# A change to a kernel

A Trainium2 kernel in Tile. Each change is traced through the code before it is run; then its result is given, and at the end why.

## The inputs

From the reference program:

~~~python
kernel_name = 'mk_adj_preln_d2_adj_512_a450c2'
def setup_inputs(seed: int = 0):
    np.random.seed(seed)
    _w = jnp.asarray
    def _rec_inputs():
        import jax
        import jax.numpy as jnp
        _gk = jax.random.key(seed)
        x = -0.0002928 + 1 * jax.random.normal(jax.random.fold_in(_gk, 1), (128, 128, 512), jnp.float32)
        _a = jax.random.bernoulli(jax.random.fold_in(_gk, 2), 0.03125, (128, 128, 128))
        _a = jnp.logical_or(_a, jnp.swapaxes(_a, -1, -2))
        _a = jnp.logical_or(_a, jnp.eye(128, dtype=bool))
        _af = _a.astype(jnp.float32)
        _af = _af * jax.random.uniform(jax.random.fold_in(_gk, 3), (128, 128, 128), jnp.float32, 0.05, 1)
        adj = _af
        _nm = jnp.ones((128, 128), dtype=bool)
        nodemask = jnp.where(_nm, 1.0, 0.0).astype(jnp.float32)
        return x, adj, nodemask
    x, adj, nodemask = _rec_inputs()
    def _L0_gnn_setup():
        import jax, jax.numpy as jnp
        import numpy as np
        B, N, DIN, DOUT, K = (4, 2048, 512, 512, 3)
        key = jax.random.key(seed)
        ks = jax.random.split(key, 8)
        X = jax.random.normal(ks[0], (B, N, DIN), dtype=jnp.float32)
        A = jax.random.uniform(ks[1], (B, N, N), dtype=jnp.float32)
        Wv = jax.random.normal(ks[2], (DIN, DOUT), dtype=jnp.float32) * 0.02
        bv = jax.random.normal(ks[3], (DOUT,), dtype=jnp.float32) * 0.02
        aw = jax.random.normal(ks[4], (2 * DOUT, 1), dtype=jnp.float32) * 0.05
        ab = jax.random.normal(ks[5], (1,), dtype=jnp.float32) * 0.05
        Wk = jax.random.normal(ks[6], (K, DIN, DOUT), dtype=jnp.float32) * 0.02
        bk = jax.random.normal(ks[7], (K, DOUT), dtype=jnp.float32) * 0.02
        return {'X': X, 'A': A, 'Wv': Wv, 'bv': bv, 'aw': aw, 'ab': ab, 'Wk': Wk, 'bk': bk}
    _L0_gnn_all = _L0_gnn_setup()
    _L0_gnn_in = {k: v for k, v in _L0_gnn_all.items() if k in ('Wv', 'bv', 'aw', 'ab', 'Wk', 'bk', )}
    del _L0_gnn_all
    def _L1_gnn_setup():
        import jax, jax.numpy as jnp
        import numpy as np
        B, N, IN_DIM, ATT_DIM = (2, 8192, 512, 512)
        key = jax.random.key(seed)
        k1, k2, k3, k4 = jax.random.split(key, 4)
        X = jax.random.normal(k1, (B, N, IN_DIM), dtype=jnp.float32)
        adj = jax.random.uniform(k2, (B, N, N), dtype=jnp.float32)
        mask = jnp.ones((B, N), dtype=jnp.float32)
        Wqk = jax.random.normal(k3, (IN_DIM, 2 * ATT_DIM), dtype=jnp.float32) / np.sqrt(IN_DIM)
        Wv = jax.random.normal(k4, (IN_DIM, IN_DIM), dtype=jnp.float32) / np.sqrt(IN_DIM)
        return {'X': X, 'adj': adj, 'mask': mask, 'Wqk': Wqk, 'Wv': Wv}
    _L1_gnn_all = _L1_gnn_setup()
    _L1_gnn_in = {k: v for k, v in _L1_gnn_all.items() if k in ('Wqk', 'Wv', )}
    del _L1_gnn_all
    return {
        "x": x,
        "adj": adj,
        "nodemask": nodemask,
        "L0_gnn_Wv": _L0_gnn_in["Wv"],
        "L0_gnn_bv": _L0_gnn_in["bv"],
        "L0_gnn_aw": _L0_gnn_in["aw"],
        "L0_gnn_ab": _L0_gnn_in["ab"],
        "L0_gnn_Wk": _L0_gnn_in["Wk"],
        "L0_gnn_bk": _L0_gnn_in["bk"],
        "L1_gnn_Wqk": _L1_gnn_in["Wqk"],
        "L1_gnn_Wv": _L1_gnn_in["Wv"],
    }
~~~

## The kernel

This version passes the check below.

~~~python
from contextlib import ExitStack
import concourse.bass as bass
import concourse.tile as tile
from concourse import mybir
from concourse.masks import make_identity
from concourse._compat import with_exitstack
FP = mybir.dt.float32
AF = mybir.ActivationFunctionType
OP = mybir.AluOpType
AX = mybir.AxisListType
@with_exitstack
def kernel_body(
    ctx: ExitStack,
    tc: tile.TileContext,
    x: bass.AP,
    adj: bass.AP,
    nodemask: bass.AP,
    wv0: bass.AP,
    bv0: bass.AP,
    aw: bass.AP,
    ab: bass.AP,
    wk: bass.AP,
    bk: bass.AP,
    wqk: bass.AP,
    wv1: bass.AP,
    out: bass.AP,
):
    nc = tc.nc
    B, N, D = x.shape
    K = wk.shape[0]
    P = 128
    DC = D // P
    HC = DC // 2
    HD = D // 2
    G = 2
    S32 = 32
    Q = P // S32
    NP = B // G
    EPS = 1e-5
    W2 = HD + 1
    assert N == P and B <= P and B % G == 0 and D == 4 * P and K == 3
    const = ctx.enter_context(tc.tile_pool(name="const", bufs=1))
    loads = ctx.enter_context(tc.tile_pool(name="loads", bufs=3))
    front = ctx.enter_context(tc.tile_pool(name="front", bufs=2))
    small = ctx.enter_context(tc.tile_pool(name="small", bufs=3))
    psum = ctx.enter_context(tc.tile_pool(name="psum", bufs=1, space=bass.MemoryType.PSUM))
    dram = ctx.enter_context(tc.tile_pool(name="dram", bufs=3, space=bass.MemoryType.DRAM))
    setup_ctx = ExitStack()
    setup = setup_ctx.enter_context(tc.tile_pool(name="setup", bufs=1))
    late, done = {}, {}
    a1, b1, c1, e1, a2, b2, c2, e2 = (psum.tile([P, D], FP, name=n) for n in
                                      ("a1", "b1", "c1", "e1", "a2", "b2", "c2", "e2"))
    set1, set2 = (a1, b1, c1, e1), (a2, b2, c2, e2)
    def bcast(ap, offset, n):
        return bass.AP(tensor=ap.tensor, offset=ap.offset + offset, ap=[[0, P], [1, n]])
    xg, ag, agb = {}, {}, {}
    def load_x(p):
        xg[p] = loads.tile([P, G, D], FP, name="xg")
        nc.sync.dma_start(xg[p], x[p * G:(p + 1) * G].rearrange("b n d -> n b d"))
    def load_adj(p):
        s = slice(p * G, (p + 1) * G)
        ag[p] = loads.tile([P, G, N], FP, name="ag")
        nc.sync.dma_start(ag[p], adj[s].rearrange("b n m -> n b m"))
        agb[p] = loads.tile([P, G, Q, S32], FP, name="agb", bufs=2)
        v = adj[s].rearrange("g (q b) (c i) -> c b (g q) i", b=S32, i=S32)
        for c in range(Q):
            nc.gpsimd.dma_start(agb[p][c * S32:(c + 1) * S32].rearrange("p g q i -> p (g q) i"), v[c])
    nc.scalar.preload_act_table_set("natural_log_exp_and_others")
    r2 = const.tile([P, DC, 2, W2], FP, name="r2")
    t2 = const.tile([P, 4, HC, W2], FP, name="t2")
    r10 = const.tile([P, DC, 2, 2, HD], FP, name="r10")
    t10 = const.tile([P, 4, HC, 2 * HD], FP, name="t10")
    rl = const.tile([P, DC, 2, 2, HD], FP, name="rl")
    tl = const.tile([P, 4, HC, 2 * HD], FP, name="tl")
    wqk_sb = tl.rearrange("p t c o -> p (t c o)").rearrange("p (c o) -> p c o", c=DC)
    wv0_sb = t10[:, :2].rearrange("p t c o -> p (t c) o")
    wqt = setup.tile([P, DC, Q, DC, S32], FP, name="wqt")
    wkt = setup.tile([P, DC, D], FP, name="wkt")
    aw_bc = setup.tile([P, 2, D], FP, name="aw_bc")
    awr = t10[0:1, 2].rearrange("p c o -> p (c o)")
    bkr = t10[:K, 3, 0]
    nm = setup.tile([B, N], FP, name="nm")
    ab_bc = setup.tile([P, 1], FP, name="ab_bc")
    awc = setup.tile([P, 2, DC], FP, name="awc")
    bvc = setup.tile([P, DC], FP, name="bvc")
    load_x(0)
    for c in range(DC):
        nc.sync.dma_start(wqk_sb[:, c, :], wqk[c * P:(c + 1) * P])
    nc.scalar.dma_start(awr, aw.rearrange("n o -> o n"))
    nc.gpsimd.dma_start(bvc, bv0.rearrange("(p c) -> p c", c=DC))
    nc.gpsimd.dma_start(awc, aw.rearrange("(a p c) o -> p a (c o)", a=2, c=DC))
    nc.gpsimd.dma_start(ab_bc, bcast(ab, 0, 1))
    nc.gpsimd.dma_start(nm, nodemask)
    nc.gpsimd.dma_start(bkr, bk)
    ident = const.tile([P, P], FP, name="ident")
    make_identity(nc, ident)
    eps = const.tile([P, 1], FP, name="eps")
    nc.vector.memset(eps, EPS)
    ones = const.tile([P, P], FP, name="ones")
    nc.vector.memset(ones, 1.0)
    bias_a = const.tile([P, 2, HD], FP, name="bias_a")
    bias_e = const.tile([P, 2, HD], FP, name="bias_e")
    nc.gpsimd.memset(bias_a[:, 0], 0.0)
    nc.gpsimd.memset(bias_e[:, 0], 0.0)
    def rows(dst, w):
        for c in range(DC):
            nc.sync.dma_start(dst[c * S32:(c + 1) * S32],
                              w[c * P:(c + 1) * P].rearrange("(f a) o -> a f o", a=S32))
    def rows_by_halves(dst, w):
        for nh in range(2):
            rows(dst[:, :, nh], w[:, nh * HD:(nh + 1) * HD])
    rows(wv0_sb, wv0)
    rows_by_halves(r2[:, :, :, :HD], wk[2])
    load_x(1)
    for k in range(2):
        rows_by_halves(r10[:, :, :, k, :], wk[1 - k])
    def spread(dst, col):
        nc.tensor.transpose(dst, col.to_broadcast([P, P]), ident)
    def combine(r, t):
        nc.vector.tensor_sub(t[0], r[0, 1], r[0, 0])
        nc.vector.tensor_sub(t[1], r[1, 1], t[0])
        nc.vector.tensor_sub(t[2], r[1, 1], r[0, 1])
        done["right"] = nc.vector.tensor_sub(t[3], r[1, 0], t[1]).ins
        return dict(zip((5, 6, 7, 4, 1, 2, 3), t + [r[0, 0], r[1, 0], r[1, 1]]))
    def halves(r):
        blocks = {(kh, nh): r[:, kh * HC:(kh + 1) * HC, nh] for kh in range(2) for nh in range(2)}
        return {at: b.rearrange("p c k o -> p c (k o)") if len(b.shape) == 4 else b
                for at, b in blocks.items()}
    cz = const.tile([P, 1], FP, name="cz")
    maskT = const.tile([P, B], FP, name="maskT")
    wscale = const.tile([P, B], FP, name="wscale")
    def attention_columns():
        for a, bank in enumerate((b2, c2)):
            nc.tensor.matmul(bank, ones[0:1, :], awr[:, a * D:(a + 1) * D], start=True, stop=True)
            nc.scalar.copy(aw_bc[:, a, :], bank)
        for f in range(DC):
            for a in range(2):
                junk = front.tile([P, D], FP, name="junk", bufs=1)
                nc.vector.scalar_tensor_tensor(junk, wv0_sb[:, f], 1.0, aw_bc[:, a, :], op0=OP.mult,
                                               op1=OP.mult, accum_out=r2[:, f, a, HD:W2])
    def attention_constant():
        ccol = small.tile([P, 2], FP, name="ccol", bufs=1)
        for a in range(2):
            nc.vector.scalar_tensor_tensor(awc[:, a], awc[:, a], 1.0, bvc, op0=OP.mult,
                                           op1=OP.mult, accum_out=ccol[:, a:a + 1])
        for a in range(2):
            nc.tensor.matmul(e2[:, 0:1], ones, ccol[:, a:a + 1], start=(a == 0), stop=(a == 1))
        nc.vector.tensor_add(cz, e2[:, 0:1], ab_bc)
    def masks():
        nc.tensor.transpose(a2[:, :B], nm, ident[:B, :B])
        nc.scalar.copy(maskT, a2[:, :B])
        nc.scalar.activation(wscale, maskT, AF.Copy, scale=float(D) ** -0.5)
    def bias():
        nc.tensor.matmul(b2, ones[:K, :], bkr, start=True, stop=True)
        nc.scalar.copy(bias_a[:, 1], b2[:, :HD])
        nc.vector.tensor_sub(bias_e[:, 1], b2[:, HD:], bias_a[:, 1])
    def weights_transposed():
        banks = [a2, e2, a1, b1, c1, e1]
        for c in range(DC):
            for a in range(2):
                bank = banks[(c * 2 + a) % len(banks)]
                pt = bank.rearrange("p (o i) -> p o i", o=DC)
                for o in range(DC):
                    at = a * D + o * P
                    nc.tensor.transpose(pt[:, o, :], wqk_sb[:, c, at:at + P], ident)
                if a:
                    nc.scalar.copy(wkt[:, :, c * P:(c + 1) * P], pt)
                else:
                    nc.scalar.copy(wqt[:, :, :, c, :], pt.rearrange("p o (f a) -> p o f a", f=Q))
    def score_matrix(f):
        bank = set1[f]
        for o in range(DC):
            nc.tensor.matmul(bank, wqt[:, o, f].rearrange("p c a -> p (c a)"), wkt[:, o],
                             start=(o == 0), stop=(o == DC - 1))
        nc.scalar.copy(rl[:, f, :, 0, :], bank.rearrange("p (h o) -> p h o", h=2))
    def norm_relu(src, name, pool, permuted=False, bufs=1):
        mv = small.tile([P, G, 2], FP, name="mv")
        for j in range(G):
            st = small.tile([P, 6], FP, name="st")
            nc.vector.bn_stats(st, src[:, j, :])
            nc.vector.bn_aggr(mv[:, j, :], st)
        mean, var = mv[:, :, 0], mv[:, :, 1]
        r = small.tile([P, 6, G], FP, name="r")
        nc.scalar.activation(r[:, 0], var, AF.Ln, bias=eps)
        nc.scalar.activation(r[:, 1], r[:, 0], AF.Exp, scale=-0.5)
        nc.vector.tensor_mul(r[:, 2], r[:, 1], r[:, 1])
        nc.vector.scalar_tensor_tensor(r[:, 3], var, EPS, r[:, 2], op0=OP.add, op1=OP.mult)
        nc.vector.tensor_scalar(r[:, 4], r[:, 3], -0.5, 1.5, op0=OP.mult, op1=OP.add)
        rs = small.tile([P, 2, G], FP, name="rs")
        nc.vector.tensor_mul(rs[:, 0], r[:, 1], r[:, 4])
        nc.vector.scalar_tensor_tensor(rs[:, 1], mean, -1.0, rs[:, 0], op0=OP.mult, op1=OP.mult)
        h = pool.tile([P, G, D], FP, name=name, bufs=bufs)
        for j in range(G):
            to, at = h[:, j, :], src[:, j, :]
            if permuted:
                to, at = unpermuted(to), at.rearrange("p (c f a) -> p c f a", c=DC, f=Q)
            nc.scalar.activation(to, at, AF.Relu, bias=rs[:, 1, j:j + 1], scale=rs[:, 0, j:j + 1])
        return h
    def unpermuted(h):
        return h.rearrange("p (f c a) -> p c f a", c=DC, f=Q)
    wcols = [const.tile([P, S32], FP, name=f"wcol{i}") for i in range(3)]
    for t in wcols:
        nc.gpsimd.memset(t, 0.0)
    HV, LEFT, Y2, PZ, T, TT, AT, X1, H2, LEFT2 = ({} for _ in range(10))
    def by_blocks(h):
        hd = dram.tile([G, P, D], FP, name="hd")
        nc.sync.dma_start(hd.rearrange("g n d -> n g d"), h)
        hv = front.tile([P, G, Q, P], FP, name="hv")
        v = hd.rearrange("g (q b) (c i) -> c b (g q) i", b=S32, i=P)
        for c in range(DC):
            at = hv[c * S32:(c + 1) * S32].rearrange("p g q i -> p (g q) i")
            done["hv"] = nc.sync.dma_start(at, v[c]).ins
        return hv
    def transposed(hv, dst):
        for j in range(G):
            nc.vector.transpose(dst[:, j].rearrange("p f (n b) -> p f n b", n=Q),
                                hv[:, j].rearrange("p n (f a) -> p f n a", f=Q))
    def transposed_by_pe(h, dst, banks):
        for j in range(G):
            pt = banks[j].rearrange("p (f n) -> p f n", f=Q)
            for f in range(Q):
                nc.tensor.transpose(pt[:, f, :], h[:, j, f * P:(f + 1) * P], ident)
            (nc.vector.tensor_copy if j else nc.scalar.copy)(dst[:, j], pt)
    def left_sums(hT, pool, name, bufs):
        blocks = {(j, kh): hT[:, j, kh * HC:(kh + 1) * HC].rearrange("p c n -> p (c n)")
                  for j in range(G) for kh in range(2)}
        s = pool.tile([P, 4, HC * N], FP, name=name, bufs=bufs)
        nc.vector.tensor_add(s[:, 0], blocks[1, 0], blocks[1, 1])
        nc.vector.tensor_sub(s[:, 1], s[:, 0], blocks[0, 0])
        nc.vector.tensor_sub(s[:, 2], blocks[0, 0], blocks[1, 0])
        done["left"] = nc.vector.tensor_sub(s[:, 3], blocks[0, 1], s[:, 1]).ins
        return dict(zip((5, 6, 7, 3, 1, 2, 4), [s[:, i] for i in range(4)] +
                        [blocks[0, 0], blocks[0, 1], blocks[1, 1]]))
    def strassen(banks, left, right, s, first, ends, steps={}):
        w = right[1].shape[-1]
        a, b, c, e = (t[:, :w] for t in banks)
        def product(bank, i, start=False):
            for k in range(HC):
                nc.tensor.matmul(bank, left[i][:, k * P:(k + 1) * P], right[i][:, k],
                                 start=(start and k == 0), stop=(k == HC - 1),
                                 skip_group_check=True)
            if i in steps:
                steps[i]()
        product(a, 1, first)
        nc.scalar.copy(b, a)
        product(e, 5, first)
        nc.scalar.copy(s[:, 0], e)
        product(b, 6)
        nc.scalar.copy(c, b)
        product(a, 2)
        ends[0, 0](a)
        product(c, 7)
        nc.scalar.copy(s[:, 1], c)
        ends[1, 1](e, s[:, 1])
        product(b, 3)
        ends[0, 1](b, s[:, 0])
        product(c, 4)
        ends[1, 0](c)
    def norm0(p):
        h = norm_relu(xg[p], "h", front)
        HV[p] = by_blocks(h)
    def begin(p):
        hT = front.tile([P, G, DC, N], FP, name="x")
        transposed(HV.pop(p), hT)
        LEFT[p] = left_sums(hT, front, "sx", 2)
    def y2(p):
        y = Y2[p] = front.tile([P, G, 2, W2], FP, name="y2")
        s = front.tile([P, 2, W2], FP, name="s2", bufs=1)
        strassen(set2, LEFT[p], right2, s, True, {
            (0, 0): lambda a: nc.scalar.copy(y[:, 0, 0], a),
            (1, 1): lambda e, t: nc.vector.tensor_add(y[:, 1, 1], e, t),
            (0, 1): lambda b, t: nc.vector.tensor_add(y[:, 0, 1], b, t),
            (1, 0): lambda c: nc.scalar.copy(y[:, 1, 0], c)})
        if p > 1:
            t = small.tile([P, G, S32], FP, name="pzt", bufs=1)
            nc.vector.transpose(t, y[:, :, 0, W2 - S32:])
            d = dram.tile([G, Q, S32], FP, name="pzd")
            nc.gpsimd.dma_start(d.rearrange("g q b -> q g b"), t[S32 - 1::S32])
            PZ[p] = front.tile([P, G, N], FP, name="pz", bufs=1)
            nc.gpsimd.dma_start(PZ[p].rearrange("p g n -> p (g n)"), bcast(d, 0, G * N))
        else:
            PZ[p] = a2[:, :G * N].rearrange("p (g n) -> p g n", g=G)
            for j in range(G):
                spread(PZ[p][:, j, :], y[:, j, 0, HD:])
    def attention(p, room):
        a, y, pz = ag.pop(p), Y2[p], PZ.pop(p)
        z = room.rearrange("p (g n) -> p g n", g=G)
        for j in range(G):
            nc.vector.tensor_scalar(z[:, j, :], pz[:, j, :], y[:, j, 1, HD:], cz, op0=OP.add, op1=OP.add)
        nc.vector.scalar_tensor_tensor(z, z, 0.2, z, op0=OP.mult, op1=OP.max)
        nc.scalar.activation(z, z, AF.Exp)
        d = small.tile([P, 2, G], FP, name="d")
        for j in range(G):
            nc.vector.scalar_tensor_tensor(z[:, j, :], z[:, j, :], 1.0, a[:, j, :], op0=OP.mult,
                                           op1=OP.mult, accum_out=d[:, 0, j:j + 1])
        nc.vector.tensor_scalar(d[:, 0], d[:, 0], 1e-12, None, op0=OP.add)
        nc.vector.reciprocal(d[:, 1], d[:, 0])
        t = T[p] = front.tile([P, G, N], FP, name="t", bufs=1)
        for j in range(G):
            done["t"] = nc.vector.tensor_scalar(t[:, j, :], z[:, j, :], d[:, 1, j:j + 1], None,
                                                op0=OP.mult).ins
        AT[p] = front.tile([P, G, N], FP, name="aT", bufs=3)
        nc.vector.transpose(AT[p].rearrange("p g n -> p (g n)"),
                            agb.pop(p).rearrange("p g q i -> p (g q i)"))
        for j in range(G):
            b = p * G + j
            nc.scalar.activation(AT[p][:, j, :], AT[p][:, j, :], AF.Copy, scale=maskT[:, b:b + 1])
    def t_transposed(p):
        t, tt = T.pop(p), front.tile([P, G, N], FP, name="tt", bufs=1)
        pt = a2[:, :G * N].rearrange("p (g n) -> p g n", g=G)
        for j in range(G):
            nc.tensor.transpose(pt[:, j, :], t[:, j, :], ident)
        nc.scalar.copy(tt, pt)
        TT[p] = tt
    def seed():
        nc.scalar.copy(a1, bias_a.rearrange("p k o -> p (k o)"))
        nc.scalar.copy(e1, bias_e.rearrange("p k o -> p (k o)"))
    blocks1 = [(0, 0, a1), (1, 1, e1), (0, 1, b1), (1, 0, c1)]
    def behind(what, op, *args):
        with tc.issue_after(done[what]):
            return op(*args)
    def y10(p, steps):
        s = front.tile([P, 2, D], FP, name="s0", bufs=1)
        strassen(set1, LEFT.pop(p), right10, s, False, {
            (0, 0): lambda a: None,
            (1, 1): lambda e, t: behind("left" if p else "t", nc.vector.tensor_add, e, e, t),
            (0, 1): lambda b, t: behind("left" if p else "t", nc.vector.tensor_add, b, b, t),
            (1, 0): lambda c: None}, steps)
        return s
    def inner(p):
        y = Y2.pop(p)
        z = front.tile([P, G, 2, HD], FP, name="zz", bufs=1)
        for j, nh, bank in blocks1:
            nc.tensor.matmul(bank[:, :HD], TT[p][:, j, :], y[:, j, nh, :HD], start=False, stop=True,
                             skip_group_check=True)
            nc.scalar.copy(z[:, j, nh], bank[:, :HD])
        return z
    def outer(p, z):
        tt, xs = TT.pop(p), xg.pop(p)
        hb = X1[p] = front.tile([P, G, D], FP, name="x1", bufs=3)
        for j, nh, bank in blocks1:
            nc.tensor.matmul(bank[:, HD:], tt[:, j, :], z[:, j, nh], start=False, stop=True,
                             skip_group_check=True)
        for j, nh, bank in blocks1:
            at = slice(nh * HD, (nh + 1) * HD)
            behind("left", nc.vector.scalar_tensor_tensor, hb[:, j, at], bank[:, HD:], 0.0,
                   xs[:, j, at], OP.max, OP.add)
    def aggregate(p, j, bank):
        to, h2 = bank, H2[p][:, j, :]
        if p == NP - 1:
            to, h2 = bank.rearrange("p (c f a) -> p c f a", c=DC, f=Q), unpermuted(h2)
        nc.tensor.matmul(to, AT[p][:, j, :], h2, start=True, stop=True)
    def layer1(p, steps={}):
        if p + 1 < NP:
            yv = late["p"].tile([P, G, 2, 2, HD], FP, name="yv")
        else:
            yv = t10[:, :2].rearrange("p t c o -> p (t c o)").rearrange(
                "p (j h k d) -> p j h k d", j=G, h=2, k=2)
        o = {(j, nh): yv[:, j, nh].rearrange("p k d -> p (k d)") for j in range(G) for nh in range(2)}
        s = late["p"].tile([P, 2, D], FP, name="s1")
        w = wcols[p % 3]
        last = p == NP - 1
        def end12(b, t):
            nc.vector.tensor_add(o[0, 1], b, t)
            aggregate(p, 0, a2)
            if last:
                score(p, yv, w, a2, 0)
                finish_graph(p, yv, w, 0, b1)
        def end22(e, t):
            nc.vector.tensor_add(o[1, 1], e, t)
            if last:
                end(t[:, :G])
        strassen(set2, LEFT2.pop(p), rightl, s, True, {
            (0, 0): lambda a: nc.scalar.copy(o[0, 0], a),
            (1, 1): end22,
            (0, 1): end12,
            (1, 0): lambda c: nc.scalar.copy(o[1, 0], c)}, steps)
        aggregate(p, 1, e2)
        if last:
            score(p, yv, w, e2, 1)
            finish_graph(p, yv, w, 1, c1)
        else:
            score(p, yv, w, a2, 0)
            score(p, yv, w, e2, 1)
        return yv, w, s
    def finish_graph(p, yv, w, j, bank):
        pw = bank[:, :G * N].rearrange("p (g n) -> p g n", g=G)
        spread(pw[:, j, :], w[:, j:j + 1])
        finish(small.tile([P, G], FP, name="peak"), p, yv, w, pw, slice(j, j + 1))
    def score(p, yv, w, agg, j):
        junk = front.tile([P, D], FP, name="junk", bufs=1)
        b = p * G + j
        nc.vector.scalar_tensor_tensor(
            junk.rearrange("p (k d) -> p k d", k=2), agg.rearrange("p (k d) -> p k d", k=2),
            wscale[:, b:b + 1], yv[:, j, :, 0, :], op0=OP.mult, op1=OP.mult,
            accum_out=w[:, j:j + 1])
    def spread_scores(col):
        t = small.tile([P, S32], FP, name="pwt", bufs=1)
        nc.vector.transpose(t, col)
        d = dram.tile([G, Q, S32], FP, name="pwd")
        for j in range(G):
            nc.gpsimd.dma_start(d[j], t[j::S32])
        dst = front.tile([P, G, N], FP, name="pw", bufs=1)
        nc.gpsimd.dma_start(dst.rearrange("p g n -> p (g n)"), bcast(d, 0, G * N))
        return dst
    def finish(peak, p, yv, ws, pw, graphs=slice(0, G)):
        w = ws[:, :6 * G].rearrange("p (k g) -> p k g", g=G)
        js = range(G)[graphs]
        nc.vector.tensor_reduce(peak[:, graphs], pw[:, graphs, :], AX.X, OP.max, negate=True)
        for j in js:
            ej = front.tile([P, N], FP, name="ej")
            nc.scalar.activation(ej, pw[:, j, :], AF.Exp, bias=peak[:, j:j + 1],
                                 accum_out=w[:, 2, j:j + 1])
        w = w[:, :, graphs]
        nc.vector.tensor_add(w[:, 3], w[:, 0], peak[:, graphs])
        nc.scalar.activation(w[:, 4], w[:, 3], AF.Exp)
        nc.vector.reciprocal(w[:, 5], w[:, 2])
        nc.vector.tensor_mul(w[:, 3], w[:, 4], w[:, 5])
        x1 = X1[p]
        for at, j in enumerate(js):
            o = x1[:, j, :].rearrange("p (k d) -> p k d", k=2)
            nc.vector.scalar_tensor_tensor(o, yv[:, j, :, 1, :], w[:, 3, at:at + 1], o,
                                           op0=OP.mult, op1=OP.add)
        nc.sync.dma_start(out[p * G:(p + 1) * G][graphs].rearrange("b n d -> n b d"), x1[:, graphs])
    ends = []
    def end(peak):
        while ends:
            finish(peak, *ends.pop())
    h0 = norm_relu(xg[0], "h", front, True)
    weights_transposed()
    hT0 = front.tile([P, G, DC, N], FP, name="x")
    transposed_by_pe(h0, hT0, (a2, e2))
    attention_columns()
    attention_constant()
    bias()
    LEFT[0] = left_sums(hT0, front, "sx", 2)
    score_matrix(0)
    score_matrix(1)
    masks()
    right2 = combine(halves(r2), [t2[:, i] for i in range(4)])
    with tc.issue_after(done["right"]):
        norm0(1)
    right10 = combine(halves(r10), [t10[:, i] for i in range(4)])
    with tc.issue_after(done["right"]), tc.issue_after(done["hv"]):
        for p in range(2):
            load_adj(p)
        y2(0)
        attention(0, front.tile([P, D], FP, name="junk", bufs=1)[:, :G * N])
        load_x(2)
        load_adj(2)
        rows_by_halves(rl[:, :, :, 1, :], wv1)
    score_matrix(2)
    score_matrix(3)
    seed()
    for p in range(NP + 1):
        if p < NP:
            def lefts():
                if p + 1 < NP:
                    behind("t", begin, p + 1)
                if p > 0:
                    behind("left", hidden_left)
            def hidden_left():
                X2 = late["p"].tile([P, G, DC, N], FP, name="x2")
                transposed(HV2, X2)
                LEFT2[p - 1] = left_sums(X2, late["p"], "sx2", 1)
            s0 = y10(p, {1: lefts, 6: lambda: t_transposed(p)})
            end(s0[:, 0, :G])
            z = inner(p)
            if p + 1 < NP:
                y2(p + 1)
            outer(p, z)
            if p == 0:
                setup_ctx.close()
                late["p"] = ctx.enter_context(tc.tile_pool(name="late", bufs=1))
            if p + 1 < NP:
                seed()
            H2[p] = norm_relu(X1[p], "h2", late["p"], p == NP - 1)
            if p + 1 < NP:
                HV2 = by_blocks(H2[p])
            if p + 2 < NP:
                norm0(p + 2)
            if p + 3 < NP:
                load_x(p + 3)
                load_adj(p + 3)
        room = None
        if p > 0:
            def last_left():
                hT = front.tile([P, G, DC, N], FP, name="x")
                transposed_by_pe(H2[p], hT, (b1, c1))
                LEFT2[p] = left_sums(hT, front, "sx", 2)
            yv, w, s = layer1(p - 1, {3: last_left} if p == NP - 1 else {})
            if p < NP:
                ends.append((p - 1, yv, w, spread_scores(w)))
            room = s[:, 0, :G * N]
        if p + 1 < NP:
            attention(p + 1, front.tile([P, D], FP, name="junk", bufs=1)[:, :G * N]
                      if room is None else room)
        if p == 0:
            rightl = behind("t", combine, halves(rl), [tl[:, i] for i in range(4)])
_INS = ['x', 'adj', 'nodemask', 'L0_gnn_Wv', 'L0_gnn_bv', 'L0_gnn_aw', 'L0_gnn_ab', 'L0_gnn_Wk',
        'L0_gnn_bk', 'L1_gnn_Wqk', 'L1_gnn_Wv']
def kernel(**inputs):
    import numpy as _np
    import concourse.bacc as _bacc
    import concourse.tile as _tile
    from concourse import mybir as _mybir
    from concourse.bass_utils import run_bass_kernel_spmd as _run
    nc = _bacc.Bacc("TRN2", target_bir_lowering=False, num_devices=1)
    arrays, args = {}, []
    for name in _INS:
        a = _np.ascontiguousarray(inputs[name])
        arrays[f"in_{name}_dram"] = a
        args.append(nc.dram_tensor(f"in_{name}_dram", a.shape, _mybir.dt.from_np(a.dtype), kind="ExternalInput").ap())
    args.append(nc.dram_tensor("out_0_dram", inputs['x'].shape, _mybir.dt.float32, kind="ExternalOutput").ap())
    with _tile.TileContext(nc) as tc:
        kernel_body(tc, *args)
    r = _run(nc, [arrays], core_ids=[0])
    return r.results[0]["out_0_dram"]
~~~

## The check

Each version is built for the chip and then run in the instruction-level simulator with its race detector on. The run must end, and the outputs must be finite and agree with the reference within bounds. A version can fail by a data race, a semaphore race, a deadlock, NaN or inf, wrong values, a read of memory that it has not written, or a refusal by the build. The simulator fills memory that was never written with NaN and refuses most reads of bytes that still belong to an earlier tile. Tile gives a tile its slot at its first write; tiles of one tag take their slots in the order in which the code first writes them, while other ready work may be reordered; a deadlock over slots is found when the kernel is built. The race detector takes semaphore waits and drains, with what follows from them, as order. Queue order serves between TensorE's matmuls and transposes, except in the row-tile case below; on another engine it does not order a compute instruction's write after an earlier compute instruction's read, whatever the distance. It also counts as data races, when nothing orders them, two engines on one PSUM bank and 32-partition quadrant, reads included; two matmuls from different row tiles of one tiling mode into one bank and quadrant; and two Pool instructions in which different Q7 cores both read or both write the same 16 partitions, the cores being counted from each operand's start partition. A wait on an engine's compute instruction covers its earlier compute instructions. Most reads of SBUF or PSUM bytes last written under another tensor's name are refused, padding included.

## Change 1, to the kernel above

~~~diff
--- before.py
+++ after.py
@@ -194,7 +194,8 @@
             to, at = h[:, j, :], src[:, j, :]
             if permuted:
                 to, at = unpermuted(to), at.rearrange("p (c f a) -> p c f a", c=DC, f=Q)
-            nc.scalar.activation(to, at, AF.Relu, bias=rs[:, 1, j:j + 1], scale=rs[:, 0, j:j + 1])
+            done[name] = nc.scalar.activation(to, at, AF.Relu, bias=rs[:, 1, j:j + 1],
+                                              scale=rs[:, 0, j:j + 1]).ins
         return h
     def unpermuted(h):
         return h.rearrange("p (f c a) -> p c f a", c=DC, f=Q)
@@ -371,7 +372,7 @@
             if last:
                 end(t[:, :G])
         strassen(set2, LEFT2.pop(p), rightl, s, True, {
-            (0, 0): lambda a: nc.scalar.copy(o[0, 0], a),
+            (0, 0): lambda a: behind("h2", nc.scalar.copy, o[0, 0], a),
             (1, 1): end22,
             (0, 1): end12,
             (1, 0): lambda c: nc.scalar.copy(o[1, 0], c)}, steps)
@@ -459,6 +460,8 @@
                     behind("t", begin, p + 1)
                 if p > 0:
                     behind("left", hidden_left)
+                if p + 2 < NP:
+                    behind("left", norm0, p + 2)
             def hidden_left():
                 X2 = late["p"].tile([P, G, DC, N], FP, name="x2")
                 transposed(HV2, X2)
@@ -474,11 +477,9 @@
                 late["p"] = ctx.enter_context(tc.tile_pool(name="late", bufs=1))
             if p + 1 < NP:
                 seed()
-            H2[p] = norm_relu(X1[p], "h2", late["p"], p == NP - 1)
+            H2[p] = norm_relu(X1[p], "h2", late["p"], p == NP - 1, 2)
             if p + 1 < NP:
                 HV2 = by_blocks(H2[p])
-            if p + 2 < NP:
-                norm0(p + 2)
             if p + 3 < NP:
                 load_x(p + 3)
                 load_adj(p + 3)
~~~

### Trace

1. Hunks in order.
   - `norm_relu` records its last Relu in `done[name]`, under keys "h" and "h2".
   - `layer1` puts the ACT copy of bank a2 into `o[0, 0]` behind `done["h2"]`.
   - `lefts` gains `behind("left", norm0, p + 2)`. This touches tags h, mv, st, r, rs, hd and hv.
   - `H2[p]` passes `bufs=2` in `late`, one more 4096-byte slot.
   - The later `norm0(p + 2)` is removed.

2. Names. Does the new "h" key collide with "hv" or "left"? They are separate keys. `layer1` first runs at p=1, after `H2[0]` and `H2[1]` set "h2". At p=0 "left" is already set by `LEFT[0]`, then again by `begin(1)` just before norm0. `late["p"]` does not exist at p=0, but norm0 uses only `front`, `small` and `dram`, and `hidden_left` is skipped.

3. Inputs of the moved norm0. At p=0 it reads `xg[2]`, loaded by `load_x(2)` before the loop. At p=30 it reads `xg[32]`, loaded at p=29 by `load_x(p + 3)`. The last call is p=61 with `xg[63]`, loaded at p=60. Three xg slots hold p, p+1, p+2; the one for p+2 came from p-1, whose last reader is `outer(p-1)`, one trip earlier.

4. hv has two slots. Could the new order close a cycle? Allocations are now N(1), N(2), H(0), N(3), H(1), and so on.
   - N(2) takes the free slot. H(0) takes N(1)'s, last read by `begin(1)` in trip 0's `lefts`.
   - In trip 30, N(32) needs N(31)'s slot, read by `begin(31)`, which precedes norm0 in `lefts`. H(30) needs H(29)'s, read by `hidden_left` in the same `lefts`.
   - At p=62 there is no norm0; H(62) takes N(63)'s slot, read by `begin(63)` earlier in that trip. At p=63 `hidden_left` reads H(62).

   Every release precedes the next first write.

5. HV dictionary and `h`. `begin(p + 1)` pops before norm0 stores key p+2. The single h slot previously served norm0(p+1), whose only later reader is the `hd` store, one trip back. For norm0(1) it was h0, read by the PE transposes earlier. No reader of the old h waits for the new one.

6. Position inside `strassen`: `steps[1]` runs inside `product(a, 1, first)`, before `nc.scalar.copy(b, a)`. So norm0's ACT work may now precede that copy. Can it wait on it? Ln needs bn_aggr, which needs xg and the edge to "left". That edge needs hidden_left's inputs HV2 and slots x2 and sx2, last used by `layer1(p-2)` in trip p-1. `begin` needs an x and an sx slot used by `y10(p-1)`. Nothing there depends on trip p's bank copies, so this costs at most delay.

7. h2 slots and the new ACT edge. In trip p, `H2[p]` is written before `aggregate(p-1, ...)` is traced. With one slot, the Relu of H2[p] would need aggregate(p-1). Would the copy behind that Relu then block? aggregate 0 writes a2, which the copy must first read, so one slot would make a cycle. With two, H2[p] takes H2[p-2]'s slot, released by `layer1(p-2)` in trip p-1. H2[0] and H2[1] take fresh slots. At p=63 H2[63] needs H2[61], aggregated in trip 62; `last_left` then reads H2[63] without needing a release. At p=64 the edge points to H2[63]'s Relu, long traced.

8. Does H2[p]'s Relu need anything of layer1(p-1)? It needs X1[p] from `outer(p)`, thus set1 banks, TT[p] and zz. X1[p]'s slot is X1[p-3]'s, finished by `end` in trip p-1. T[p] came from `attention(p)` in trip p-1. None of these lead to the copy.

9. Small tags. mv, st, r and rs have three slots and each use finishes inside one norm_relu; the reordering only permutes complete uses. hd is a DRAM tile, read by its own by_blocks.

10. Space per partition: const about 88.6 KB, loads 17.4 KB, front about 69.7 KB, small about 1.1 KB, so 176.8 KB in decimal. late grows from 20480 to 24576 bytes, giving about 201.4 KB against roughly 213 KB usable (224 KiB less the 16 KiB scratch in the Trainium skill's SBUF size accounting). Setup, about 21.2 KB, has closed before late opens. It fits by more than 5 KiB.

11. Ordering and legality. No engine or operand changed; the copy still reads PSUM on ScalarE. Both new edges join instructions of one engine and point backwards in trace order. The data waits for h, hv, h2 and a2 still come from tile accesses, so the removed block takes no wait away that its moved copy lacks.

12. Weighing. The riskiest access is the a2 copy held behind H2[p]'s Relu. It is closed by the `2` passed in the `norm_relu(X1[p], "h2", ...)` call. The hv rotation also closes. The forecast is a pass, the remaining doubt being a slot cycle in the scheduler's ordering.

Verdict before the run: it passes the check (chance of passing: 88 in 100).

### Result

The version passed the check.

## Why change 1 passed

A near version deadlocked:

~~~text
DeadlockException: Deadlock detected!
Tile agb_927 (needed by I-928, InstDMACopy from kernel.py::67) is waiting for a slot of tag 'agb' (without tag= or offset=, a tile's tag is its name) of pool 'loads' (bufs=2); all of that tag's slots are held by agb_537, agb_710.
Tile aT_981 (needed by I-982, InstStreamTranspose from kernel.py::304) is waiting for a slot of tag 'aT' (without tag= or offset=, a tile's tag is its name) of pool 'front' (bufs=3); all of that tag's slots are held by aT_365, aT_555, aT_764.
[cut]
~~~

From that version to this one:

~~~diff
--- before.py
+++ after.py
@@ -478,5 +478,5 @@
             if p + 1 < NP:
                 seed()
-            H2[p] = norm_relu(X1[p], "h2", late["p"], p == NP - 1)
+            H2[p] = norm_relu(X1[p], "h2", late["p"], p == NP - 1, 2)
             if p + 1 < NP:
                 HV2 = by_blocks(H2[p])
~~~

The place most likely to break is the new edge `behind("h2", nc.scalar.copy, o[0, 0], a)`. In trip p, `H2[p]` is written before `layer1(p - 1)` is traced, so the copy waits for H2[p]'s last Relu. The matmul `aggregate(p, 0, a2)`, called there for p-1, overwrites a2 and must follow that copy. It also reads H2[p-1].

With one h2 slot, H2[p]'s Relu needs H2[p-1] released, the release needs the aggregate, the aggregate needs the copy, and the copy needs the Relu. The first such ring is in trip 1. The argument `2` opens it: H2[1] takes a fresh slot, and later H2[p] reuses that of H2[p-2], whose aggregates belong to trip p-1.

The near version differs only in that `2` and deadlocks. The printed part of its message names agb and aT, not h2. Likely these are downstream: aT_365, aT_555 and aT_764 fit AT[0] to AT[2]. AT[0] is held until pair 0's two aggregates, so AT[3] (aT_981) cannot start, agb[3] is not read, and agb_927 gets no slot. The ring comes from the code, and the slot rule from the stated check and the message.

On a chip. No chip run of this version is shown, and a pass in the simulator leaves that open.

The trace in hindsight. The forecast was right. Step 7 decided it: it derived the one-slot cycle and closed it with `bufs=2`, which the near version's run supports. Step 7 also says `last_left` "reads H2[63] without needing a release"; in fact it takes new x and sx tiles, each from two slots. The slots come from pair 62 and were released by `y10(62)` in trip 62, so the conclusion stands. Step 10's setup "about 21.2 KB" recounts to 21044 bytes before padding; its 176.8 KB holds. Its figures for late do not: yv takes 8192 bytes and s1, x2, sx2 and each h2 slot 4096, so late grows from 24576 to 28672 bytes and the total is about 205.5 KB, not 201.4. That still fits in 208 KiB, by about 7.3 KiB. The pass settles the doubts over the hv rotation, the earlier norm0 and the slot order in the scheduler.

To carry over. When an ordering edge makes the reader of a PSUM bank wait on the write of a rotating tile, check whether releasing that tile's slot needs an instruction that overwrites the same bank. If it does, count whether the slots let the write go ahead without that release.
